# A change to a kernel

A Trainium2 kernel in raw Bass. Each change is traced through the code before it is run; then its result is given, and at the end why.

## The inputs

From the reference program:

~~~python
kernel_name = 'mk_gnn_resnorm_d2_gnn_r8_17d0fb'
~~~

The reference program's inputs, by name, type and shape:

~~~text
x: float32 [12500, 128]
src: int32 [400000]
dst: int32 [400000]
edge_attr_64: float32 [400000, 64]
edge_weight: float32 [400000]
L0_gnn_W_self1: float32 [128, 150]
L0_gnn_W_neigh1: float32 [128, 150]
L0_gnn_b1: float32 [150]
L0_gnn_W_self2: float32 [150, 128]
L0_gnn_W_neigh2: float32 [150, 128]
L0_gnn_b2: float32 [128]
L1_gnn_We1: float32 [64, 128]
L1_gnn_be1: float32 [128]
L1_gnn_We2: float32 [128, 128]
L1_gnn_be2: float32 [128]
L1_gnn_Wt: float32 [1, 128]
L1_gnn_bt: float32 [128]
L1_gnn_Wn1: float32 [256, 128]
L1_gnn_bn1: float32 [128]
L1_gnn_Wn2: float32 [128, 128]
L1_gnn_bn2: float32 [128]
~~~

## The kernel

This version passes the check below. Parts that the changes do not touch are left out, as marked.

~~~python
from contextlib import ExitStack
import concourse.bass as bass
from concourse import mybir
FP32 = mybir.dt.float32
BF16 = mybir.dt.bfloat16
I32 = mybir.dt.int32
ALU = mybir.AluOpType
ACT = mybir.ActivationFunctionType
AX = mybir.AxisListType
ds = bass.ds
P = 128
TILES = 5
GROUP = TILES * P
UNROLL = 5
WIN = 64
BLOCK = 500
SUB = 125
# ... lines 18 to 25 stand in the diff
def wait_for(eng, sem, count):
    if isinstance(count, int) and count < 1:
        return
    eng.wait_ge(sem, count)
def copy_rows(eng, out, in_, sem):
    for a, b in ((0, 112), (112, SUB)):
        eng.dma_start(out[a:b], in_[a:b]).then_inc(sem, 16)
def edge_sweep(eng, step, total, unroll, lag, peel=2):
    for i in range(peel):
        for q in range(unroll):
            step(i, q)
    with eng.Fori(peel, total // unroll) as i:
        for q in range(unroll):
            step(i, q)
    for q in range(lag):
        step(total // unroll + q // unroll, q % unroll)
def item(i, q, lag, unroll, total):
    if q < lag:
        i, q = i - 1, q + unroll
    n = i * unroll + q - lag
    if isinstance(n, int) and not 0 <= n < total:
        return None
    return n, i, q - lag
def node_sweep(eng, step, total, lag=0):
    peel = 9
    for n in range(peel):
        step(n, n % 2, n // 2)
    with eng.Fori(0, (total - peel) // 2) as i:
        for q in range(2):
            step(i * 2 + (peel + q), (peel + q) % 2, i + (peel + q) // 2)
    for n in range(total, total + lag):
        step(n, n % 2, n // 2)
def block_before(n, slot, turn, lag, total):
    m = n - lag
    if isinstance(m, int):
        return (m, m % 2, m // 2) if 0 <= m < total else None
    if lag % 2 == 0:
        return m, slot, turn - lag // 2
    return m, 1 - slot, turn - (lag + 1) // 2 + slot
def load_and_index(nc, m, d, t, sb, pb, sem):
    rows = m.E // SUB
    dst_i, src_i = sb("dst_i", [SUB, rows], I32), sb("src_i", [SUB, rows], I32)
    dst_f, src_f = dst_i[:].bitcast(FP32), src_i[:].bitcast(FP32)
    rest = sb("rest", [SUB, rows], FP32)
    parts = sb("parts", [SUB, 3, rows], BF16)
    wt_row = sb("wt_row", [1, P], FP32)
    wt_parts = sb("wt_parts", [1, 3, P], BF16)
    groups_row = rows // GROUP
    low = sb("low", [SUB, groups_row], FP32)
    span = sb("span", [SUB, groups_row], FP32)
# ... lines 76 to 83 stand in the diff
    dst_in, src_in, weight_in, params_in = sem("dst_in"), sem("src_in"), sem("weight_in"), sem("params_in")
    identity_ready, iota_ready, ones_ready = sem("identity_ready"), sem("iota_ready"), sem("ones_ready")
    dst_float, src_float, iota_float = sem("dst_float"), sem("src_float"), sem("iota_float")
    low_ready, part_cut, part_taken, wt_ready = sem("low_ready"), sem("part_cut"), sem("part_taken"), sem("wt_ready")
    low_stored, parts_stored, wt_stored = sem("low_stored"), sem("parts_stored"), sem("wt_stored")
    low_back, wt_back = sem("low_back"), sem("wt_back")
    flipped, even_copied, odd_copied = sem("flipped"), sem("even_copied"), sem("odd_copied")
    chain, pool_chain, iota_spread = sem("chain"), sem("pool_chain"), sem("iota_spread")
    flips = [(src, out, k, j) for src, out in ((src_f, t.src_idx), (dst_f, t.rel))
             for k in range(groups_row) for j in range(TILES)]
    def take_flip(copy, n):
        _, out, k, j = flips[n]
        return copy(out[:].rearrange("p (q k) j -> p q k j", k=groups_row)[:, :, k, j], flip[n % FLIPS][:, 0:SUB])
    with nc.Block() as block:
        @block.sync
        def _(sp):
            copy_rows(sp, src_i, d["src"].rearrange("(q r) -> q r", q=SUB), src_in)
            copy_rows(sp, dst_i, d["dst"].rearrange("(q r) -> q r", q=SUB), dst_in)
            copy_rows(sp, rest, d["edge_weight"].rearrange("(q r) -> q r", q=SUB), weight_in)
            sp.dma_start(wt_row[:], d["Wt"]).then_inc(weight_in, 16)
            sp.wait_ge(low_ready, 1)
            sp.dma_start(d["low"].rearrange("(q k) -> q k", q=SUB), low[:]).then_inc(low_stored, 16)
            sp.dma_start(d["span"].rearrange("(q k) -> q k", q=SUB), span[:]).then_inc(low_stored, 16)
            sp.wait_ge(low_stored, 32)
            sp.dma_start(t.fast_base[:], d["low"].partition_broadcast(P)).then_inc(low_back, 16)
# ... lines 109 to 121 left out
        def _(act):
            act.wait_ge(src_in, 32)
            nc.scalar.copy(src_f, src_i[:]).then_inc(src_float, 1)
            loads = [
                (t.We1[:], d["We1"]), (t.We2[:], d["We2"]), (t.Wm_x[:], d["Wm1"][0:P, :]), (t.Wm_e[:], d["Wm1"][P:2 * P, :]),
                (t.Wm2[:], d["Wm2"]), (t.Ws1[:], d["Ws1"]), (t.Wn1[:], d["Wn1"]),
                (t.Wn2a[:], d["Wn2"][0:P, :]), (t.Wn2b[:], d["Wn2"][P:m.H, :]),
                (t.Ws2a[:], d["Ws2"][0:P, :]), (t.Ws2b[:], d["Ws2"][P:m.H, :]),
# ... lines 130 to 132 left out
                (t.b2[:], d["b2"].partition_broadcast(P)), (t.bm1[:], d["bm1"].partition_broadcast(P)),
# ... lines 134 to 137 left out
            for n in range(0, len(flips), 2):
                act.wait_ge(flipped, n + 1)
                take_flip(nc.scalar.copy, n).then_inc(even_copied, 1)
            act.wait_ge(weight_in, 48)
            for c in range(3):
                if c > 0:
                    act.wait_ge(part_taken, c)
                nc.scalar.copy(parts[:, c, :], rest[:]).then_inc(part_cut, 1)
            act.wait_ge(params_in, 16 * len(loads))
        @block.gpsimd
        def _(pool):
            nc.gpsimd.memset(t.identity[:], 0.0).then_inc(pool_chain, 1)
            pool.wait_ge(pool_chain, 1)
# ... lines 151 to 157 stand in the diff
            nc.gpsimd.memset(t.zeros[:], 0.0).then_inc(ones_ready, 1)
            nc.gpsimd.memset(t.sums[:], 0.0).then_inc(ones_ready, 1)
        @block.vector
        def _(dve):
            done = [0]
            def then(ins):
                done[0] += 1
# ... lines 165 to 171 stand in the diff
                take_flip(nc.vector.tensor_copy, n).then_inc(odd_copied, 1)
            dve.wait_ge(dst_in, 32)
            nc.vector.tensor_copy(dst_f, dst_i[:]).then_inc(dst_float, 1)
            dve.wait_ge(dst_float, 1)
            by_group = dst_f.rearrange("q (k e) -> q k e", e=GROUP)
            then(nc.vector.tensor_reduce(low[:], by_group, axis=AX.X, op=ALU.min))
            then(nc.vector.tensor_reduce(span[:], by_group, axis=AX.X, op=ALU.max))
            nc.vector.tensor_tensor(span[:], span[:], low[:], ALU.subtract).then_inc(low_ready, 1)
            for n in range(len(flips) // 2 + (len(flips) // 2 + 1) % 2, len(flips), 2):
                dve.wait_ge(flipped, n + 1)
                take_flip(nc.vector.tensor_copy, n).then_inc(odd_copied, 1)
            dve.wait_ge(weight_in, 48)
            then(nc.vector.tensor_copy(wt_parts[:, 0, :], wt_row[:]))
            then(nc.vector.tensor_tensor(wt_row[:], wt_row[:], wt_parts[:, 0, :], ALU.subtract))
            then(nc.vector.tensor_copy(wt_parts[:, 1, :], wt_row[:]))
            then(nc.vector.tensor_tensor(wt_row[:], wt_row[:], wt_parts[:, 1, :], ALU.subtract))
            nc.vector.tensor_copy(wt_parts[:, 2, :], wt_row[:]).then_inc(wt_ready, 1)
            for c in range(2):
                dve.wait_ge(part_cut, c + 1)
                nc.vector.tensor_tensor(rest[:], rest[:], parts[:, c, :], ALU.subtract).then_inc(part_taken, 1)
            dve.wait_ge(low_back, 32)
            then(nc.vector.tensor_reduce(widest[:], span_all[:], axis=AX.X, op=ALU.max))
# ... lines 194 to 202 stand in the diff
            then(nc.vector.tensor_scalar(passes_f[:], is_slow[0:1, :], float(m.WINDOWS - 1), 1.0, ALU.mult, ALU.add))
            then(nc.vector.tensor_copy(t.passes[:], passes_f[:]))
            then(nc.vector.memset(t.base_now[:], 0.0))
            then(nc.vector.memset(t.slow_base[:], 0.0))
        @block.tensor
        def _(pe):
            pe.wait_ge(ones_ready, 2)
            pe.wait_ge(iota_float, 1)
            nc.tensor.matmul(t.iota_ps[:, 0:WIN], t.ones_row[:], iota_f[:], start=True, stop=True).then_inc(iota_spread, 1)
            pe.wait_ge(identity_ready, 1)
            pe.wait_ge(src_float, 1)
            for n, (source, _, k, j) in enumerate(flips):
# ... lines 215 to 218 left out
                nc.tensor.transpose(flip[n % FLIPS][:, 0:SUB],
                                    source.rearrange("q (k p j) -> q k j p", p=P, j=TILES)[:, k, j, :],
                                    t.identity[0:SUB, 0:SUB]).then_inc(flipped, 1)
            pe.wait_ge(iota_spread, 1)
def set_windows(nc, dve, m, t, chain, base_ready):
    done = [0]
    def then(ins):
        done[0] += 1
        ins.then_inc(chain, 1)
        dve.wait_ge(chain, done[0])
# ... lines 229 to 232 left out
    then(nc.vector.tensor_tensor(t.slow_base[:], t.slow_base[:], t.window_step[:], ALU.add))
    nc.vector.tensor_copy(t.base_int[:], t.base_next[0:1, :]).then_inc(base_ready, 1)
    dve.wait_ge(base_ready, 1)
def one_hot(nc, t, hot, g, slot):
    return nc.vector.tensor_tensor(
        hot[:, slot],
        t.iota_ps[:, 0:WIN].unsqueeze(1).to_broadcast([P, TILES, WIN]),
        t.rel[:, ds(g, 1), :].rearrange("p o j -> p (o j)").unsqueeze(2).to_broadcast([P, TILES, WIN]), ALU.is_equal)
def gather_groups(nc, pool, m, table, idx, rows, idx_loaded, sums_ready, gathers_started, rows_arrived):
    def step(i, q):
        g = i * UNROLL + q
        wait_for(pool, sums_ready, g - UNROLL + 1)
        pool.wait_ge(idx_loaded, g + 1)
        pool.sem_inc(gathers_started, 1)
        for j in range(TILES):
            nc.gpsimd.indirect_dma_start(
                out=rows[:, q, j, :], out_offset=None, in_=table,
                in_offset=bass.IndirectOffsetOnAxis(ap=idx[:, q, j:j + 1], axis=0)).then_inc(rows_arrived[q][j], 16)
    edge_sweep(pool, step, m.NG, UNROLL, 0)
    for slot in rows_arrived:
        for tile_arrived in slot:
            pool.wait_ge(tile_arrived, m.NG // UNROLL * 16)
def clear_counts(nc, sems, gathered=False):
    if gathered:
        nc.gpsimd.dma_reset()
    for s in sems:
# ... lines 259 to 269 stand in the diff
        with eng.Fori(1, m.PIECES) as k:
            for q in range(2 * UNROLL):
                fn(eng, k, q)
    with nc.Block() as block:
        @block.sync
# ... lines 275 to 282 stand in the diff
        def _(pe):
            every_piece(pe, side.tensor)
        @block.scalar
        def _(act):
# ... lines 287 to 299 stand in the diff
    dve.wait_ge(chain, k * 2 + 2)
    wait_for(dve, mean_used, k)
# ... lines 302 to 333 stand in the diff
            nc.tensor.matmul(p_hB, t.Wn1[:, P:m.H], mean[:], start=False, stop=True).then_inc(h_summed, 1)
# ... lines 335 to 352 stand in the diff
            nc.scalar.activation(hB[:], p_hB, ACT.Relu, bias=t.b1b[:, 0:1]).then_inc(h_ready, 1)
# ... lines 354 to 363 stand in the diff
    side.stored, side.count = stored, 32
# ... lines 365 to 376 stand in the diff
    moments_ready, std_ready, scale_ready = sem("moments_ready"), sem("std_ready"), sem("scale_ready")
# ... lines 378 to 443 stand in the diff
    side.sems = [own_in, chain, mean_ready, mean_flipped, u_ready, stats_ready, aggregate_started, moments_ready, std_ready,
                 scale_ready, normed_ready, twice_ready, x1_flipped, x1_copied, y_summed, y_ready, storing, stored]
    return side
def sum_neighbours(nc, m, d, t, table, count_degrees, nodes_step, sb, pb, sem):
    side = nodes_step(nc, m, d, t, sb, pb, sem)
    idx = sb("idx", [P, UNROLL, TILES], I32)
    rows = sb("rows", [P, UNROLL, TILES, P], FP32)
    hot = sb("hot", [P, UNROLL, TILES, WIN], FP32)
    bank = (0, 1, 0, 1, 2)
    win = [pb(f"win{b}", [P, 512], FP32) for b in range(3)]
    idx_loaded, gathers_started = sem("idx_loaded"), sem("gathers_started")
    rows_arrived = [[sem(f"rows_arrived{q}_{j}") for j in range(TILES)] for q in range(UNROLL)]
    hot_ready, sums_ready, window_added = sem("hot_ready"), sem("sums_ready"), sem("window_added")
    chain, base_ready = sem("chain"), sem("base_ready")
    sems = [idx_loaded, gathers_started, *[a for slot in rows_arrived for a in slot], hot_ready, sums_ready, window_added, chain, base_ready, *side.sems]
    def one_pass():
        with nc.Block() as block:
# ... lines 461 to 464 left out
            def _(act):
                def step(i, q):
                    now = item(i, q, 0, UNROLL, m.NG)
                    if now:
                        g, _, slot = now
                        wait_for(act, sums_ready, g - UNROLL + 1)
# ... lines 471 to 477 stand in the diff
                def step(i, q):
                    now = item(i, q, 0, UNROLL, m.NG)
                    if now:
                        g, _, slot = now
                        wait_for(dve, sums_ready, g - UNROLL + 1)
                        one_hot(nc, t, hot, g, slot).then_inc(hot_ready, 1)
                    late = item(i, q, 2, UNROLL, m.NG)
                    if late:
                        g, _, slot = late
                        base = dve.value_load(t.base_int[0:1, ds(g, 1)], min_val=0, max_val=m.N)
                        wait_for(dve, window_added, g)
                        dve.wait_ge(sums_ready, g + 1)
                        w = ds(base, WIN)
                        if count_degrees:
                            nc.vector.tensor_tensor(t.degree[:, w], t.degree[:, w], win[bank[slot]][:, WIN:2 * WIN], ALU.add)
                        nc.vector.tensor_tensor(t.sums[:, w], t.sums[:, w], win[bank[slot]][:, 0:WIN],
# ... lines 494 to 501 stand in the diff
                    now = item(i, q, 0, UNROLL, m.NG)
                    if now:
                        g = now[0]
                        wait_for(pe, window_added, g - 1)
                        pe.wait_ge(hot_ready, g + 1)
                        for j in range(TILES):
                            pe.wait_ge(rows_arrived[q][j], i * 16 + 16)
                        for j in range(TILES):
                            last = nc.tensor.matmul(win[bank[q]][:, 0:WIN], rows[:, q, j, :], hot[:, q, j, :],
                                                    start=j == 0, stop=j == TILES - 1)
                        if count_degrees:
                            for j in range(TILES):
                                last = nc.tensor.matmul(win[bank[q]][:, WIN:2 * WIN], t.ones[:], hot[:, q, j, :],
# ... lines 515 to 536 stand in the diff
    with nc.Fori(0, m.WINDOWS, fine * fine) as outer:
        with nc.If(outer < passes):
            with nc.Fori(0, fine * fine, fine) as middle:
                with nc.If(outer + middle < passes):
                    with nc.Fori(0, fine) as inner:
                        with nc.If(outer + middle + inner < passes):
                            one_pass()
def clear_sums(nc, m, d, t, tiles, degree_row, sb, pb, sem):
    width = m.N + WIN
    cuts = [0, width // 3, 2 * width // 3, width]
    degree_stored = sem("degree_stored")
    with nc.Block() as block:
# ... lines 549 to 558 left out
        def _(act):
            for tile in tiles:
                nc.scalar.copy(tile[:, cuts[2]:cuts[3]], t.zeros[:, 0:1].to_broadcast([P, cuts[3] - cuts[2]]))
        @block.sync
        def _(sp):
            if degree_row:
                sp.dma_start(d["degree"].rearrange("(o n) -> o n", o=1), t.degree[0:1, 0:m.N]).then_inc(degree_stored, 16)
# ... lines 566 to 570 left out
def norm_buffers(sb, sem):
    k = Names()
    k.u, k.normed = sb("u", [SUB, 2, NJ, P], FP32), sb("normed", [SUB, 2, NJ, P], FP32)
    k.stats, k.moments = sb("stats", [SUB, 2, NJ, 6], FP32), sb("moments", [SUB, 2, NJ, 2], FP32)
    k.std, k.scale = sb("std", [SUB, 2, NJ], FP32), sb("scale", [SUB, 2, NJ], FP32)
    k.u_ready, k.stats_ready, k.aggregates_started = sem("u_ready"), sem("stats_ready"), sem("aggregates_started")
    k.moments_ready, k.std_ready, k.scale_ready = sem("moments_ready"), sem("std_ready"), sem("scale_ready")
    k.normed_ready = sem("normed_ready")
    return k
def norm_moments(nc, dve, k, b, s):
    dve.wait_ge(k.u_ready, b + 1)
    for j in range(NJ):
        last = nc.vector.bn_stats(k.stats[:, s, j, :], k.u[:, s, j, :])
    last.then_inc(k.stats_ready, 1)
    dve.wait_ge(k.stats_ready, b + 1)
    dve.sem_inc(k.aggregates_started, 1)
    for j in range(NJ):
        last = nc.vector.bn_aggr(k.moments[:, s, j, :], k.stats[:, s, j, :])
    last.then_inc(k.moments_ready, 1)
def norm_std(nc, act, t, k, b, s):
    act.wait_ge(k.moments_ready, b + 1)
    nc.scalar.activation(k.std[:, s, :], k.moments[:, s, :, 1], ACT.Sqrt, bias=t.eps[0:SUB, 0:1]).then_inc(k.std_ready, 1)
def norm_apply(nc, dve, k, b, s):
    dve.wait_ge(k.std_ready, b + 1)
    nc.vector.reciprocal(k.scale[:, s, :], k.std[:, s, :]).then_inc(k.scale_ready, 1)
    dve.wait_ge(k.scale_ready, b + 1)
    for j in range(NJ):
        last = nc.vector.tensor_scalar(k.normed[:, s, j, :], k.u[:, s, j, :], k.moments[:, s, j, 0:1],
                                       k.scale[:, s, j:j + 1], ALU.subtract, ALU.mult)
    last.then_inc(k.normed_ready, 1)
def third_nodes(nc, m, d, t, sb, pb, sem):
    twice = sb("twice", [SUB, 2, NJ, P], FP32)
    degrees = sb("degrees", [1, 2, BLOCK], FP32)
    total = sb("total", [P, 2, NJ, SUB], FP32)
    p_out = [pb("p_out0", [P, 512], FP32), pb("p_out1", [P, 512], FP32)]
    k = norm_buffers(sb, sem)
    degrees_in = [sem("degrees_in0"), sem("degrees_in1")]
    twice_in, stored = [sem("twice_in0"), sem("twice_in1")], [sem("stored0"), sem("stored1")]
    total_ready, out_summed = sem("total_ready"), sem("out_summed")
    with nc.Block() as block:
        @block.sync
        def _(sp):
            def step(n, slot, turn):
                now = block_before(n, slot, turn, 0, m.NB)
                if now:
                    wait_for(sp, k.u_ready, n - 1)
# ... lines 617 to 619 left out
                late = block_before(n, slot, turn, 3, m.NB)
                if late:
                    b, s, _ = late
                    sp.wait_ge(k.normed_ready, b + 1)
                    copy_rows(sp, node_rows(d["out"], b), k.normed[:, s].rearrange("p j f -> p (j f)"), stored[s])
            node_sweep(sp, step, m.NB, 3)
            for slot in range(2):
                sp.wait_ge(stored[slot], 32 * ((m.NB + 1 - slot) // 2))
        @block.gpsimd
        def _(pool):
            def step(n, slot, turn):
                wait_for(pool, out_summed, n - 1)
# ... lines 632 to 635 left out
        def _(act):
            def step(n, slot, turn):
# ... lines 638 to 640 left out
        def _(pe):
            def step(n, slot, turn):
                pe.wait_ge(degrees_in[slot], turn * 16 + 16)
                pe.wait_ge(total_ready, n + 1)
                wait_for(pe, k.u_ready, n - 1)
                for j in range(NJ):
                    out = p_out[slot][0:SUB, j * P:(j + 1) * P]
                    nc.tensor.matmul(out, total[:, slot, j, :], t.Wm2[:], start=True, stop=False)
                    last = nc.tensor.matmul(out, degrees[:, slot].rearrange("o (p j) -> o j p", j=NJ)[:, j, :],
                                            t.bm2[0:1, :], start=False, stop=True)
                last.then_inc(out_summed, 1)
            node_sweep(pe, step, m.NB)
        @block.vector
        def _(dve):
            def step(n, slot, turn):
                now = block_before(n, slot, turn, 0, m.NB)
                if now:
                    b, s, use = now
                    dve.wait_ge(out_summed, b + 1)
                    dve.wait_ge(twice_in[s], use * 32 + 32)
                    wait_for(dve, k.normed_ready, b - 1)
                    nc.vector.tensor_tensor(k.u[:, s].rearrange("p j f -> p (j f)"), p_out[s][0:SUB, :],
                                            twice[:, s].rearrange("p j f -> p (j f)"), ALU.add).then_inc(k.u_ready, 1)
                    norm_moments(nc, dve, k, b, s)
                late = block_before(n, slot, turn, 1, m.NB)
                if late:
                    b, s, use = late
                    wait_for(dve, stored[s], use * 32)
                    norm_apply(nc, dve, k, b, s)
            node_sweep(dve, step, m.NB, 1)
def sum_messages(nc, m, d, t, sb, pb, sem):
    A = d["attr"].shape[1]
# ... lines 673 to 686 left out
    rows_arrived = [[sem(f"rows_arrived{q}_{j}") for j in range(TILES)] for q in range(UNROLL)]
    attr_arrived = [sem(f"attr_arrived{q}") for q in range(UNROLL)]
    when_arrived = [sem(f"when_arrived{q}") for q in range(UNROLL)]
    hot_ready, sums_ready, window_added = sem("hot_ready"), sem("sums_ready"), sem("window_added")
    chain, base_ready = sem("chain"), sem("base_ready")
# ... lines 692 to 706 left out
        k.c, k.buf, k.first = c, at % 2, at % 2 == 0
# ... lines 708 to 712 left out
    def one_pass():
        with nc.Block() as block:
# ... lines 715 to 718 left out
            def _(sp):
                def step(i, q):
                    g = i * UNROLL + q
                    wait_for(sp, attr_flipped, g * 2 - 2 * UNROLL + 2)
                    sp.dma_start(attr[:, q].rearrange("p j a -> p (j a)"),
                                 attr_d[ds(g, 1), :, :].rearrange("o p c -> (o p) c")).then_inc(attr_arrived[q], 16)
                    wait_for(sp, time_summed, g * 2 - 2 * UNROLL + 2)
# ... lines 726 to 731 left out
            def _(pe):
                def step(i, q):
# ... lines 734 to 744 left out
                    if k:
                        for j in range(k.t0, k.t1):
                            last = nc.tensor.transpose(p_attr[0:A, (j - k.t0) * P:(j - k.t0 + 1) * P], attr[:, k.slot, j, :],
                                                       t.identity[:])
                        last.then_inc(attr_flipped, 1)
# ... lines 750 to 761 left out
                    if k:
                        pe.wait_ge(gated_ready, k.c + 1)
                        wait_for(pe, msg_added, k.c)
                        for j in range(k.nt):
                            last = nc.tensor.matmul(p_msg[:, j * P:(j + 1) * P], gated[:, k.buf, j * P:(j + 1) * P], t.Wm_e[:],
                                                    start=True, stop=True)
                        last.then_inc(msg_summed, 1)
                    k = chunk(i, q, 6)
                    if k and k.first:
                        pe.wait_ge(msg_ready, k.c + 2)
                        pe.wait_ge(hot_ready, k.group + 1)
                        wait_for(pe, window_added, k.group if k.slot == 0 else k.group - 1)
                        for j in range(TILES):
                            last = nc.tensor.matmul(win[k.slot % 2][:, 0:WIN], rows[:, k.slot, j, :], hot[:, k.slot, j, :],
                                                    start=j == 0, stop=j == TILES - 1)
                        last.then_inc(sums_ready, 1)
                edge_sweep(pe, step, NC, CHUNKS, 7)
            @block.scalar
            def _(act):
                def step(i, q):
                    k = chunk(i, q, 0)
                    if k and k.first:
                        wait_for(act, msg_added, k.c - 2 * UNROLL + 2)
                        nc.scalar.copy(idx[:, k.slot, :], t.src_idx[:, ds(k.group, 1), :].rearrange("p o j -> p (o j)")
                                       ).then_inc(idx_loaded, 1)
                    if k:
                        act.wait_ge(attr_flipped, k.c + 1)
                        wait_for(act, hid_summed, k.c - 1)
                        nc.scalar.copy(attrT[:, k.buf, 0:k.w], p_attr[0:A, 0:k.w]).then_inc(attr_copied, 1)
# ... lines 791 to 809 left out
            def _(dve):
                set_windows(nc, dve, m, t, chain, base_ready)
                def step(i, q):
                    k = chunk(i, q, 2)
                    if k:
# ... lines 815 to 817 left out
                        nc.vector.scalar_tensor_tensor(gated[:, k.buf, 0:k.w], p_edge[:, 0:k.w], t.be2[:, 0:1],
                                                       gate[:, k.buf, 0:k.w], ALU.add, ALU.mult).then_inc(gated_ready, 1)
                    k = chunk(i, q, 3)
                    if k:
# ... lines 822 to 825 left out
                        nc.vector.tensor_tensor(at, p_msg[:, 0:k.w], at, ALU.add).then_inc(msg_added, 1)
                    k = chunk(i, q, 4)
                    if k and k.first:
                        wait_for(dve, sums_ready, k.group - UNROLL + 1)
                        one_hot(nc, t, hot, k.group, k.slot).then_inc(hot_ready, 1)
                    k = chunk(i, q, 7)
                    if k and k.first:
                        base = dve.value_load(t.base_int[0:1, ds(k.group, 1)], min_val=0, max_val=m.N)
                        wait_for(dve, window_added, k.group)
                        dve.wait_ge(sums_ready, k.group + 1)
                        w = ds(base, WIN)
                        nc.vector.tensor_tensor(t.sums[:, w], t.sums[:, w], win[k.slot % 2][:, 0:WIN],
                                                ALU.add).then_inc(window_added, 1)
                edge_sweep(dve, step, NC, CHUNKS, 8)
        clear_counts(nc, sems, gathered=True)
    all_passes(nc, m, t, one_pass)
def gnn(nc, d):
    m = Names()
    m.N, F = d["x"].shape
    m.E = d["src"].shape[0]
# ... lines 846 to 853 stand in the diff
    d["weight_parts"] = nc.dram_tensor("weight_parts", [3, m.E], BF16).ap()
    d["wt_parts"] = nc.dram_tensor("wt_parts_d", [3, P], BF16).ap()
    d["z"], d["own"], d["twice"], d["y"] = (nc.dram_tensor(n, [m.N, P], FP32).ap() for n in ("z_d", "own_d", "twice_d", "y_d"))
    with ExitStack() as whole:
        def run(tag, build, *args):
            with ExitStack() as part:
                sems = []
                def sem(name):
                    sems.append(part.enter_context(nc.semaphore(tag + name)))
                    return sems[-1]
                build(*args, lambda n, s, dt: part.enter_context(nc.sbuf_tensor(tag + n, s, dt)),
                      lambda n, s, dt: part.enter_context(nc.psum_tensor(tag + n, s, dt)), sem)
                clear_counts(nc, sems)
        def sb(name, shape, dt):
            return whole.enter_context(nc.sbuf_tensor(name, shape, dt))
        t = Names()
        t.rel = sb("rel", [P, m.NG, TILES], FP32)
# ... lines 871 to 876 stand in the diff
        t.ones, t.ones_row, t.eps = sb("ones", [P, P], FP32), sb("ones_row", [1, P], FP32), sb("eps", [P, 1], FP32)
        t.We1 = sb("We1", list(d["We1"].shape), FP32)
        t.We2, t.Wm_x, t.Wm_e, t.Wm2 = (sb(n, [P, P], FP32) for n in ("We2", "Wm_x", "Wm_e", "Wm2"))
        t.Ws1, t.Wn1 = sb("Ws1", [P, m.H], FP32), sb("Wn1", [P, m.H], FP32)
        t.Wn2a, t.Ws2a = sb("Wn2a", [P, P], FP32), sb("Ws2a", [P, P], FP32)
        t.Wn2b, t.Ws2b = sb("Wn2b", [m.H - P, P], FP32), sb("Ws2b", [m.H - P, P], FP32)
        t.b1a, t.b1b = sb("b1a", [P, 1], FP32), sb("b1b", [m.H - P, 1], FP32)
        t.be1, t.be2, t.bt = (sb(n, [P, 1], FP32) for n in ("be1", "be2", "bt"))
        t.b2, t.bm1, t.bm2 = (sb(n, [P, P], FP32) for n in ("b2", "bm1", "bm2"))
        t.Wt9 = sb("Wt9", [9, P], BF16)
        t.iota_ps = whole.enter_context(nc.psum_tensor("iota_ps", [P, 512], FP32))
        t.zeros = sb("zeros", [P, BLOCK], FP32)
        t.sums = sb("sums", [P, m.N + WIN], FP32)
        run("load_", load_and_index, nc, m, d, t)
        with nc.sbuf_tensor("degree", [P, m.N + WIN], FP32) as t.degree:
# ... lines 892 to 898 left out
INPUTS = {
    "x": "x", "src": "src", "dst": "dst", "edge_attr_64": "attr", "edge_weight": "edge_weight",
    "L0_gnn_W_self1": "Ws1", "L0_gnn_W_neigh1": "Wn1", "L0_gnn_b1": "b1",
    "L0_gnn_W_self2": "Ws2", "L0_gnn_W_neigh2": "Wn2", "L0_gnn_b2": "b2",
# ... lines 903 to 921 left out
~~~

## The check

Each version is built for the chip and then run in the instruction-level simulator with its race detector on. The run must end, and the outputs must be finite and agree with the reference within bounds. A version can fail by a data race, a semaphore race, a deadlock, NaN or inf, wrong values, a read of memory that it has not written, or a refusal by the build. The simulator fills memory that was never written with NaN and refuses most reads of bytes that still belong to an earlier tile.

## Change 1, to the kernel above

~~~diff
--- before.py
+++ after.py
@@ -18,8 +18,8 @@
 NJ = BLOCK // SUB
 CHUNKS = 2 * UNROLL
 CHUNK_TILES = ((0, 3), (3, 5))
-SIDE = 100
-PIECE_LAG = 2
+PARTS = 2
+PIECE = PARTS * P
 EPS = 1e-5
 class Names:
     pass
@@ -76,8 +76,10 @@
     span_all = sb("span_all", [P, m.NG], FP32)
     widest = sb("widest", [P, 1], FP32)
     is_slow, is_fast = sb("is_slow", [P, 1], FP32), sb("is_fast", [P, 1], FP32)
-    passes_f, again_f, deficit = (sb(n, [1, 1], FP32) for n in ("passes_f", "again_f", "deficit"))
-    pace_i, pace = sb("pace_i", [1, m.NG], I32), sb("pace", [1, m.NG], FP32)
+    passes_f, again_f, most = (sb(n, [1, 1], FP32) for n in ("passes_f", "again_f", "most"))
+    falls = sb("falls", [1, m.NG - 1], FP32)
+    start_f, steps, every_f = (sb(n, [1, m.PIECES], FP32) for n in ("start_f", "steps", "every_f"))
+    every_i = sb("every_i", [1, m.PIECES], I32)
     iota_i, iota_f = sb("iota_i", [1, WIN], I32), sb("iota_f", [1, WIN], FP32)
     FLIPS = 4
     flip = [pb(f"flip{n}", [P, 512], FP32) for n in range(FLIPS)]
@@ -151,7 +153,7 @@
             nc.gpsimd.affine_select(out=t.identity[:], in_=t.identity[:], compare_op=ALU.not_equal, fill=1.0,
                                     base=0, pattern=[[-1, P]], channel_multiplier=1).then_inc(identity_ready, 1)
             nc.gpsimd.iota(iota_i[:], pattern=[[1, WIN]], base=0, channel_multiplier=0).then_inc(iota_ready, 1)
-            nc.gpsimd.iota(pace_i[:], pattern=[[SIDE // UNROLL, m.NG]], base=0, channel_multiplier=0).then_inc(iota_ready, 1)
+            nc.gpsimd.iota(every_i[:], pattern=[[PIECE, m.PIECES]], base=0, channel_multiplier=0).then_inc(iota_ready, 1)
             nc.gpsimd.memset(t.ones[:], 1.0).then_inc(ones_ready, 1)
             nc.gpsimd.memset(t.ones_row[:], 1.0).then_inc(ones_ready, 1)
             nc.gpsimd.memset(t.eps[:], EPS).then_inc(ones_ready, 1)
@@ -165,7 +167,9 @@
                 ins.then_inc(chain, 1)
                 dve.wait_ge(chain, done[0])
             dve.wait_ge(iota_ready, 2)
-            nc.vector.tensor_copy(pace[:], pace_i[:])
+            then(nc.vector.tensor_copy(every_f[:], every_i[:]))
+            then(nc.vector.tensor_scalar(every_f[:], every_f[:], float(m.N - PIECE), None, ALU.min))
+            then(nc.vector.tensor_copy(t.every_start[:], every_f[:]))
             nc.vector.tensor_copy(iota_f[:], iota_i[:]).then_inc(iota_float, 1)
             for n in range(1, len(flips) // 2, 2):
                 dve.wait_ge(flipped, n + 1)
@@ -194,9 +198,18 @@
             then(nc.vector.tensor_scalar(is_slow[:], widest[:], float(WIN), None, ALU.is_ge))
             then(nc.vector.tensor_scalar(is_fast[:], widest[:], float(WIN), None, ALU.is_lt))
             then(nc.vector.tensor_scalar(t.window_step[:], is_slow[:], float(WIN), None, ALU.mult))
-            then(nc.vector.tensor_tensor(pace[:], pace[:], t.fast_base[0:1, :], ALU.subtract))
-            then(nc.vector.tensor_reduce(deficit[:], pace[:], axis=AX.X, op=ALU.max))
-            then(nc.vector.tensor_scalar(again_f[:], deficit[:], float(SIDE * (PIECE_LAG - 1)), None, ALU.is_gt))
+            then(nc.vector.memset(start_f[:, m.PIECES - 1:m.PIECES], float(m.N - PIECE)))
+            then(nc.vector.tensor_scalar(start_f[:, 0:m.PIECES - 1],
+                                         t.fast_base[0:1, :].rearrange("o (i q) -> o i q", q=UNROLL)[:, 1:, 0],
+                                         float(-PIECE), 0.0, ALU.add, ALU.max))
+            then(nc.vector.tensor_copy(t.piece_start[:], start_f[:]))
+            then(nc.vector.tensor_scalar(steps[:, 0:1], start_f[:, 0:1], 0.0, None, ALU.is_gt))
+            then(nc.vector.tensor_tensor(steps[:, 1:], start_f[:, 1:], start_f[:, 0:m.PIECES - 1], ALU.subtract))
+            then(nc.vector.tensor_scalar(steps[:, 1:], steps[:, 1:], float(PIECE), None, ALU.is_gt))
+            then(nc.vector.tensor_reduce(again_f[:], steps[:], axis=AX.X, op=ALU.max))
+            then(nc.vector.tensor_tensor(falls[:], t.fast_base[0:1, 0:m.NG - 1], t.fast_base[0:1, 1:], ALU.is_gt))
+            then(nc.vector.tensor_reduce(most[:], falls[:], axis=AX.X, op=ALU.max))
+            then(nc.vector.tensor_tensor(again_f[:], again_f[:], most[:], ALU.max))
             then(nc.vector.tensor_tensor(again_f[:], again_f[:], is_slow[0:1, :], ALU.max))
             then(nc.vector.tensor_copy(t.again[:], again_f[:]))
             then(nc.vector.tensor_scalar(t.fast_base[:], t.fast_base[:], is_fast[:, 0:1], None, ALU.mult))
@@ -259,11 +272,11 @@
         nc.gpsimd.sem_clear(s)
     nc.all_engine_barrier()
 def piece_steps(fn, eng, m, i, q):
-    for lag in (PIECE_LAG + 1, PIECE_LAG):
-        k = i - lag
+    for late in (1, 0):
+        k = i - 1 - late
         if not isinstance(k, int) or 0 <= k < m.PIECES:
-            fn(eng, k, q + (lag - PIECE_LAG) * UNROLL)
-def pieces_alone(nc, m, side):
+            fn(eng, k, q + late * UNROLL)
+def pieces_alone(nc, m, t, side):
     def every_piece(eng, fn):
         for q in range(2 * UNROLL):
             fn(eng, 0, q)
@@ -275,8 +288,8 @@
         def _(sp):
             def move(sp, k, q):
                 if q == 0:
-                    side.load(sp, k)
-                    side.store(sp, k)
+                    side.load(sp, k, t.every_start)
+                    side.store(sp, k, t.every_start)
             every_piece(sp, move)
             sp.wait_ge(side.stored, side.count * m.PIECES)
         @block.tensor
@@ -287,13 +300,17 @@
             every_piece(act, side.scalar)
         @block.vector
         def _(dve):
-            every_piece(dve, side.vector)
+            every_piece(dve, lambda dve, k, q: side.vector(dve, k, q, t.every_start))
         @block.gpsimd
         def _(pool):
             pool.wait_ge(side.stored, side.count * m.PIECES)
     clear_counts(nc, side.sems)
-def take_mean(nc, dve, t, k, inv, mean, chain, mean_used):
-    nodes = ds(k * SIDE, SIDE)
+def piece_start(eng, m, starts, k):
+    return eng.value_load(starts[0:1, ds(k, 1)], min_val=0, max_val=m.N - PIECE)
+def piece_rows(ap, first):
+    return ap[ds(first, PIECE), :].rearrange("(j p) f -> p j f", p=P)
+def take_mean(nc, dve, m, t, k, starts, inv, mean, chain, mean_used):
+    nodes = ds(piece_start(dve, m, starts, k), PIECE)
     nc.vector.tensor_scalar(inv[:], t.degree[:, nodes], 1.0, None, ALU.max).then_inc(chain, 1)
     dve.wait_ge(chain, k * 2 + 1)
     nc.vector.reciprocal(inv[:], inv[:]).then_inc(chain, 1)
@@ -302,32 +319,36 @@
     return nc.vector.tensor_tensor(mean[:], t.sums[:, nodes], inv[:], ALU.mult)
 def first_nodes(nc, m, d, t, sb, pb, sem):
     HB = m.H - P
-    x = sb("piece_x", [SIDE, P], FP32)
-    xT = sb("piece_xT", [P, SIDE], FP32)
-    inv, mean = sb("piece_inv", [P, SIDE], FP32), sb("piece_mean", [P, SIDE], FP32)
-    hA, hB = sb("piece_hA", [P, SIDE], FP32), sb("piece_hB", [HB, SIDE], FP32)
-    out = sb("piece_out", [SIDE, 2 * P], FP32)
-    p_in, p_out = pb("piece_p_in", [P, 512], FP32), pb("piece_p_out", [P, 512], FP32)
-    p_x, p_hA, p_hB = p_in[:, 0:SIDE], p_in[:, 128:128 + SIDE], p_in[0:HB, 256:256 + SIDE]
+    x = sb("piece_x", [P, PARTS, P], FP32)
+    xT = sb("piece_xT", [P, PIECE], FP32)
+    inv, mean = sb("piece_inv", [P, PIECE], FP32), sb("piece_mean", [P, PIECE], FP32)
+    hA, hB = sb("piece_hA", [P, PIECE], FP32), sb("piece_hB", [HB, PIECE], FP32)
+    z, own = sb("piece_z", [P, PARTS, P], FP32), sb("piece_own", [P, PARTS, P], FP32)
+    p_x, p_h, p_out = (pb(n, [P, 512], FP32) for n in ("piece_p_x", "piece_p_h", "piece_p_out"))
+    p_hA, p_hB = p_h[:, 0:PIECE], p_h[0:HB, PIECE:2 * PIECE]
     x_in, flipped, copied, chain = sem("x_in"), sem("x_flipped"), sem("x_copied"), sem("inv_chain")
     mean_ready, h_summed, h_ready = sem("mean_ready"), sem("h_summed"), sem("h_ready")
     out_summed, out_ready, storing, stored = sem("out_summed"), sem("out_ready"), sem("storing"), sem("stored")
-    def load(sp, k):
+    def load(sp, k, starts):
         wait_for(sp, flipped, k)
-        sp.dma_start(x[:], d["x"][ds(k * SIDE, SIDE), :]).then_inc(x_in, 16)
-    def store(sp, k):
+        sp.dma_start(x[:], piece_rows(d["x"], piece_start(sp, m, starts, k))).then_inc(x_in, 16)
+    def store(sp, k, starts):
         sp.wait_ge(out_ready, k + 1)
         sp.sem_inc(storing, 1)
-        sp.dma_start(d["z"][ds(k * SIDE, SIDE), :], out[:, 0:P]).then_inc(stored, 16)
-        sp.dma_start(d["own"][ds(k * SIDE, SIDE), :], out[:, P:2 * P]).then_inc(stored, 16)
+        first = piece_start(sp, m, starts, k)
+        sp.dma_start(piece_rows(d["z"], first), z[:]).then_inc(stored, 16)
+        sp.dma_start(piece_rows(d["own"], first), own[:]).then_inc(stored, 16)
     def tensor(pe, k, q):
         if q == 1:
             pe.wait_ge(x_in, k * 16 + 16)
-            wait_for(pe, h_ready, k)
-            nc.tensor.transpose(p_x, x[:], t.identity[0:SIDE, 0:SIDE]).then_inc(flipped, 1)
+            wait_for(pe, copied, k)
+            for j in range(PARTS):
+                last = nc.tensor.transpose(p_x[:, j * P:(j + 1) * P], x[:, j, :], t.identity[:])
+            last.then_inc(flipped, 1)
         if q == 3:
             pe.wait_ge(copied, k + 1)
             pe.wait_ge(mean_ready, k + 1)
+            wait_for(pe, h_ready, k)
             nc.tensor.matmul(p_hA, t.Ws1[:, 0:P], xT[:], start=True, stop=False)
             nc.tensor.matmul(p_hA, t.Wn1[:, 0:P], mean[:], start=False, stop=True)
             nc.tensor.matmul(p_hB, t.Ws1[:, P:m.H], xT[:], start=True, stop=False)
@@ -335,18 +356,21 @@
         if q == 6:
             pe.wait_ge(h_ready, k + 1)
             wait_for(pe, out_ready, k)
-            z, own = p_out[0:SIDE, 0:P], p_out[0:SIDE, P:2 * P]
-            nc.tensor.matmul(z, hA[:], t.Wn2a[:], start=True, stop=False)
-            nc.tensor.matmul(z, hB[:], t.Wn2b[:], start=False, stop=True)
-            nc.tensor.matmul(own, hA[:], t.Ws2a[:], start=True, stop=False)
-            nc.tensor.matmul(own, hB[:], t.Ws2b[:], start=False, stop=False)
-            nc.tensor.matmul(own, xT[:], t.identity[:], start=False, stop=False)
-            nc.tensor.matmul(own, t.ones_row[:, 0:SIDE], t.b2[0:1, :], start=False, stop=True).then_inc(out_summed, 1)
+            for j in range(PARTS):
+                part = slice(j * P, (j + 1) * P)
+                p_z, p_own = p_out[:, part], p_out[:, PIECE + j * P:PIECE + (j + 1) * P]
+                nc.tensor.matmul(p_z, hA[:, part], t.Wn2a[:], start=True, stop=False)
+                nc.tensor.matmul(p_z, hB[:, part], t.Wn2b[:], start=False, stop=True)
+                nc.tensor.matmul(p_own, hA[:, part], t.Ws2a[:], start=True, stop=False)
+                nc.tensor.matmul(p_own, hB[:, part], t.Ws2b[:], start=False, stop=False)
+                nc.tensor.matmul(p_own, xT[:, part], t.identity[:], start=False, stop=False)
+                last = nc.tensor.matmul(p_own, t.ones_row[:], t.b2[0:1, :], start=False, stop=True)
+            last.then_inc(out_summed, 1)
     def scalar(act, k, q):
         if q == 2:
             act.wait_ge(flipped, k + 1)
             wait_for(act, out_summed, k)
-            nc.scalar.copy(xT[:], p_x).then_inc(copied, 1)
+            nc.scalar.copy(xT[:], p_x[:, 0:PIECE]).then_inc(copied, 1)
         if q == 4:
             act.wait_ge(h_summed, k + 1)
             nc.scalar.activation(hA[:], p_hA, ACT.Relu, bias=t.b1a[:, 0:1])
@@ -354,10 +378,11 @@
         if q == 7:
             act.wait_ge(out_summed, k + 1)
             wait_for(act, stored, k * 32)
-            nc.scalar.copy(out[:], p_out[0:SIDE, 0:2 * P]).then_inc(out_ready, 1)
-    def vector(dve, k, q):
+            nc.scalar.copy(z[:].rearrange("p j f -> p (j f)"), p_out[:, 0:PIECE])
+            nc.scalar.copy(own[:].rearrange("p j f -> p (j f)"), p_out[:, PIECE:2 * PIECE]).then_inc(out_ready, 1)
+    def vector(dve, k, q, starts):
         if q == 2:
-            take_mean(nc, dve, t, k, inv, mean, chain, h_summed).then_inc(mean_ready, 1)
+            take_mean(nc, dve, m, t, k, starts, inv, mean, chain, h_summed).then_inc(mean_ready, 1)
             dve.wait_ge(mean_ready, k + 1)
     side = Names()
     side.load, side.store, side.tensor, side.scalar, side.vector = load, store, tensor, scalar, vector
@@ -365,12 +390,12 @@
     side.sems = [x_in, flipped, copied, chain, mean_ready, h_summed, h_ready, out_summed, out_ready, storing, stored]
     return side
 def second_nodes(nc, m, d, t, sb, pb, sem):
-    own, u, normed = (sb(n, [SIDE, P], FP32) for n in ("piece_own", "piece_u", "piece_normed"))
-    inv, mean = sb("piece_inv", [P, SIDE], FP32), sb("piece_mean", [P, SIDE], FP32)
-    stats, moments = sb("piece_stats", [SIDE, 6], FP32), sb("piece_moments", [SIDE, 2], FP32)
-    std, scale = sb("piece_std", [SIDE, 1], FP32), sb("piece_scale", [SIDE, 1], FP32)
-    x1T = sb("piece_x1T", [P, SIDE], FP32)
-    twice, y = sb("piece_twice", [SIDE, P], FP32), sb("piece_y", [SIDE, P], FP32)
+    own, u, normed = (sb(n, [P, PARTS, P], FP32) for n in ("piece_own", "piece_u", "piece_normed"))
+    inv, mean = sb("piece_inv", [P, PIECE], FP32), sb("piece_mean", [P, PIECE], FP32)
+    stats, moments = sb("piece_stats", [P, PARTS, 6], FP32), sb("piece_moments", [P, PARTS, 2], FP32)
+    std, scale = sb("piece_std", [P, PARTS], FP32), sb("piece_scale", [P, PARTS], FP32)
+    x1T = sb("piece_x1T", [P, PIECE], FP32)
+    twice, y = sb("piece_twice", [P, PARTS, P], FP32), sb("piece_y", [P, PARTS, P], FP32)
     p_mean, p_x1, p_y = (pb(n, [P, 512], FP32) for n in ("piece_p_mean", "piece_p_x1", "piece_p_y"))
     own_in, chain, mean_ready, mean_flipped = sem("own_in"), sem("inv_chain"), sem("mean_ready"), sem("mean_flipped")
     u_ready, stats_ready, aggregate_started = sem("u_ready"), sem("stats_ready"), sem("aggregate_started")
@@ -378,66 +403,80 @@
     normed_ready, twice_ready = sem("normed_ready"), sem("twice_ready")
     x1_flipped, x1_copied, y_summed, y_ready = sem("x1_flipped"), sem("x1_copied"), sem("y_summed"), sem("y_ready")
     storing, stored = sem("storing"), sem("stored")
-    def load(sp, k):
+    def load(sp, k, starts):
         wait_for(sp, u_ready, k)
-        sp.dma_start(own[:], d["own"][ds(k * SIDE, SIDE), :]).then_inc(own_in, 16)
-    def store(sp, k):
+        sp.dma_start(own[:], piece_rows(d["own"], piece_start(sp, m, starts, k))).then_inc(own_in, 16)
+    def store(sp, k, starts):
         sp.wait_ge(y_ready, k + 1)
         sp.wait_ge(twice_ready, k + 1)
         sp.sem_inc(storing, 1)
-        sp.dma_start(d["twice"][ds(k * SIDE, SIDE), :], twice[:]).then_inc(stored, 16)
-        sp.dma_start(d["y"][ds(k * SIDE, SIDE), :], y[:]).then_inc(stored, 16)
+        first = piece_start(sp, m, starts, k)
+        sp.dma_start(piece_rows(d["twice"], first), twice[:]).then_inc(stored, 16)
+        sp.dma_start(piece_rows(d["y"], first), y[:]).then_inc(stored, 16)
     def tensor(pe, k, q):
         if q == 3:
             pe.wait_ge(mean_ready, k + 1)
             wait_for(pe, u_ready, k)
-            nc.tensor.transpose(p_mean[0:SIDE, 0:P], mean[:], t.identity[:]).then_inc(mean_flipped, 1)
+            for j in range(PARTS):
+                last = nc.tensor.transpose(p_mean[:, j * P:(j + 1) * P], mean[:, j * P:(j + 1) * P], t.identity[:])
+            last.then_inc(mean_flipped, 1)
         if q == 6:
             pe.wait_ge(normed_ready, k + 1)
             wait_for(pe, x1_copied, k)
-            nc.tensor.transpose(p_x1[:, 0:SIDE], normed[:], t.identity[0:SIDE, 0:SIDE]).then_inc(x1_flipped, 1)
+            for j in range(PARTS):
+                last = nc.tensor.transpose(p_x1[:, j * P:(j + 1) * P], normed[:, j, :], t.identity[:])
+            last.then_inc(x1_flipped, 1)
         if q == 8:
             pe.wait_ge(x1_copied, k + 1)
             wait_for(pe, y_ready, k)
-            nc.tensor.matmul(p_y[0:SIDE, 0:P], x1T[:], t.Wm_x[:], start=True, stop=False)
-            nc.tensor.matmul(p_y[0:SIDE, 0:P], t.ones_row[:, 0:SIDE], t.bm1[0:1, :], start=False, stop=True
-                             ).then_inc(y_summed, 1)
+            for j in range(PARTS):
+                part = slice(j * P, (j + 1) * P)
+                nc.tensor.matmul(p_y[:, part], x1T[:, part], t.Wm_x[:], start=True, stop=False)
+                last = nc.tensor.matmul(p_y[:, part], t.ones_row[:], t.bm1[0:1, :], start=False, stop=True)
+            last.then_inc(y_summed, 1)
     def scalar(act, k, q):
         if q == 4:
             act.wait_ge(moments_ready, k + 1)
-            nc.scalar.activation(std[:], moments[:, 1:2], ACT.Sqrt, bias=t.eps[0:SIDE, 0:1]).then_inc(std_ready, 1)
+            nc.scalar.activation(std[:], moments[:, :, 1], ACT.Sqrt, bias=t.eps[:, 0:1]).then_inc(std_ready, 1)
         if q == 7:
             act.wait_ge(normed_ready, k + 1)
             wait_for(act, stored, k * 32)
             nc.scalar.mul(twice[:], normed[:], 2.0).then_inc(twice_ready, 1)
             act.wait_ge(x1_flipped, k + 1)
             wait_for(act, y_summed, k)
-            nc.scalar.copy(x1T[:], p_x1[:, 0:SIDE]).then_inc(x1_copied, 1)
+            nc.scalar.copy(x1T[:], p_x1[:, 0:PIECE]).then_inc(x1_copied, 1)
         if q == 9:
             act.wait_ge(y_summed, k + 1)
-            nc.scalar.copy(y[:], p_y[0:SIDE, 0:P]).then_inc(y_ready, 1)
-    def vector(dve, k, q):
+            nc.scalar.copy(y[:].rearrange("p j f -> p (j f)"), p_y[:, 0:PIECE]).then_inc(y_ready, 1)
+    def vector(dve, k, q, starts):
         if q == 2:
-            take_mean(nc, dve, t, k, inv, mean, chain, mean_flipped).then_inc(mean_ready, 1)
+            take_mean(nc, dve, m, t, k, starts, inv, mean, chain, mean_flipped).then_inc(mean_ready, 1)
             dve.wait_ge(mean_ready, k + 1)
         if q == 5:
             dve.wait_ge(own_in, k * 16 + 16)
             dve.wait_ge(mean_flipped, k + 1)
             wait_for(dve, normed_ready, k)
-            nc.vector.tensor_tensor(u[:], p_mean[0:SIDE, 0:P], own[:], ALU.add).then_inc(u_ready, 1)
+            nc.vector.tensor_tensor(u[:].rearrange("p j f -> p (j f)"), p_mean[:, 0:PIECE],
+                                    own[:].rearrange("p j f -> p (j f)"), ALU.add).then_inc(u_ready, 1)
             dve.wait_ge(u_ready, k + 1)
-            nc.vector.bn_stats(stats[:], u[:]).then_inc(stats_ready, 1)
+            for j in range(PARTS):
+                last = nc.vector.bn_stats(stats[:, j, :], u[:, j, :])
+            last.then_inc(stats_ready, 1)
             dve.wait_ge(stats_ready, k + 1)
             dve.sem_inc(aggregate_started, 1)
-            nc.vector.bn_aggr(moments[:], stats[:]).then_inc(moments_ready, 1)
+            for j in range(PARTS):
+                last = nc.vector.bn_aggr(moments[:, j, :], stats[:, j, :])
+            last.then_inc(moments_ready, 1)
         if q == 6:
             dve.wait_ge(std_ready, k + 1)
             nc.vector.reciprocal(scale[:], std[:]).then_inc(scale_ready, 1)
             dve.wait_ge(scale_ready, k + 1)
             wait_for(dve, twice_ready, k)
             wait_for(dve, x1_flipped, k)
-            nc.vector.tensor_scalar(normed[:], u[:], moments[:, 0:1], scale[:, 0:1], ALU.subtract, ALU.mult
-                                    ).then_inc(normed_ready, 1)
+            for j in range(PARTS):
+                last = nc.vector.tensor_scalar(normed[:, j, :], u[:, j, :], moments[:, j, 0:1], scale[:, j:j + 1],
+                                               ALU.subtract, ALU.mult)
+            last.then_inc(normed_ready, 1)
     side = Names()
     side.load, side.store, side.tensor, side.scalar, side.vector = load, store, tensor, scalar, vector
     side.stored, side.count = stored, 32
@@ -471,7 +510,7 @@
                         nc.scalar.copy(idx[:, slot, :], t.src_idx[:, ds(g, 1), :].rearrange("p o j -> p (o j)")
                                        ).then_inc(idx_loaded, 1)
                     piece_steps(side.scalar, act, m, i - 1, q)
-                edge_sweep(act, step, m.NG, UNROLL, (PIECE_LAG + 3) * UNROLL, PIECE_LAG + 3)
+                edge_sweep(act, step, m.NG, UNROLL, 3 * UNROLL, 4)
             @block.vector
             def _(dve):
                 set_windows(nc, dve, m, t, chain, base_ready)
@@ -494,8 +533,8 @@
                                                 ALU.add).then_inc(window_added, 1)
                     if q == 2:
                         dve.wait_ge(window_added, min(i * UNROLL + 1, m.NG) if isinstance(i, int) else i * UNROLL + 1)
-                    piece_steps(side.vector, dve, m, i, q)
-                edge_sweep(dve, step, m.NG, UNROLL, (PIECE_LAG + 2) * UNROLL, PIECE_LAG + 2)
+                    piece_steps(lambda dve, k, s: side.vector(dve, k, s, t.piece_start), dve, m, i, q)
+                edge_sweep(dve, step, m.NG, UNROLL, 2 * UNROLL, 3)
             @block.tensor
             def _(pe):
                 def step(i, q):
@@ -515,22 +554,22 @@
                                                         start=j == 0, stop=j == TILES - 1)
                         last.then_inc(sums_ready, 1)
                     piece_steps(side.tensor, pe, m, i, q)
-                edge_sweep(pe, step, m.NG, UNROLL, (PIECE_LAG + 2) * UNROLL, PIECE_LAG + 2)
+                edge_sweep(pe, step, m.NG, UNROLL, 2 * UNROLL, 3)
             @block.sync
             def _(sp):
-                side.load(sp, 0)
-                side.load(sp, 1)
-                side.store(sp, 0)
+                side.load(sp, 0, t.piece_start)
+                side.load(sp, 1, t.piece_start)
+                side.store(sp, 0, t.piece_start)
                 with sp.Fori(2, m.PIECES) as k:
-                    side.load(sp, k)
-                    side.store(sp, k - 1)
-                side.store(sp, m.PIECES - 1)
+                    side.load(sp, k, t.piece_start)
+                    side.store(sp, k - 1, t.piece_start)
+                side.store(sp, m.PIECES - 1, t.piece_start)
                 sp.wait_ge(side.stored, side.count * m.PIECES)
         clear_counts(nc, sems, gathered=True)
     all_passes(nc, m, t, one_pass)
     again = nc.values_load(t.again[0:1, 0:1], min_val=0, max_val=1)
     with nc.If(again > 0):
-        pieces_alone(nc, m, side)
+        pieces_alone(nc, m, t, side)
 def all_passes(nc, m, t, one_pass):
     passes = nc.values_load(t.passes[0:1, 0:1], min_val=1, max_val=m.WINDOWS)
     fine = -(-round(m.WINDOWS ** (1 / 3) * 100) // 100)
@@ -846,8 +885,9 @@
     m.H = d["Ws1"].shape[1]
     m.NG = m.E // GROUP
     m.NB = m.N // BLOCK
-    assert F == P and m.NG * GROUP == m.E and m.NG % UNROLL == 0 and m.NB * BLOCK == m.N and m.E % (SUB * GROUP) == 0 and m.NG // UNROLL * SIDE == m.N
-    m.PIECES = m.N // SIDE
+    assert F == P and m.NG * GROUP == m.E and m.NG % UNROLL == 0 and m.NB * BLOCK == m.N and m.E % (SUB * GROUP) == 0
+    m.PIECES = m.NG // UNROLL
+    assert m.PIECES * PIECE >= m.N
     m.WINDOWS = -(-m.N // WIN)
     d["low"], d["span"] = (nc.dram_tensor(n, [m.NG], FP32).ap() for n in ("group_low", "group_span"))
     d["degree"] = nc.dram_tensor("degree_d", [m.N], FP32).ap()
@@ -871,6 +911,7 @@
         t.src_idx = sb("src_idx", [P, m.NG, TILES], I32)
         t.fast_base, t.base_now, t.base_next = (sb(n, [P, m.NG], FP32) for n in ("fast_base", "base_now", "base_next"))
         t.base_int = sb("base_int", [1, m.NG], I32)
+        t.piece_start, t.every_start = sb("piece_start", [1, m.PIECES], I32), sb("every_start", [1, m.PIECES], I32)
         t.passes, t.again = sb("passes", [1, 1], I32), sb("again", [1, 1], I32)
         t.slow_base, t.window_step = sb("slow_base", [P, 1], FP32), sb("window_step", [P, 1], FP32)
         t.identity = sb("identity", [P, P], FP32)
~~~

### Trace

1. The diff, in order.
- Constants: `SIDE`/`PIECE_LAG` give way to `PARTS = 2`, `PIECE = 256`.
- `load_and_index`: `pace`, `pace_i`, `deficit` go; `most`, `falls`, `start_f`, `steps`, `every_f`, `every_i` come, with a new iota, the DVE chain for `t.every_start`, `t.piece_start`, and `t.again`.
- `piece_steps`: k is i-1 and i-2, not i-2 and i-3. `pieces_alone` gets `t` and passes `t.every_start`.
- `piece_start`, `piece_rows`, `take_mean`: the start is a register loaded from a table.
- `first_nodes`: 256-node buffers, `z`/`own` split, banks `piece_p_x`, `piece_p_h`, `piece_p_out`, and moved `copied`/`h_ready` waits.
- `second_nodes`: the same widening with j loops.
- `sum_neighbours`: new peels, tails and SP arguments.
- `gnn`: `m.PIECES = m.NG // UNROLL`, asserts, two `[1, PIECES]` I32 tables.

2. Sizes. The removed assert gave NG//5*100 = N, so an illustrative N = 10000 means NG = 500 and PIECES = 100. The new assert asks 25600 >= 10000. PIECES is the same count as before.

3. Start tables: are they written before they are read? `every_f` is copied, clamped to N-256 and copied into `t.every_start`, each inside `then`, which waits on `chain`. `start_f` gets its last element by memset. Its first 99 come from `fast_base` viewed as (i q), `[:, 1:, 0]`, which is 99 elements against `0:PIECES-1`. `t.piece_start` is copied under `then`. The DVE has already waited for `low_back` 32. The iota count stays 2, matching `iota_ready`. `fast_base` is multiplied by `is_fast` only afterwards. All are SBUF operands on VectorE. Both tables are complete before the load block ends.

4. Bounds. A low value is at most N-1, so a start lies in 0..N-257 and the last is N-256. `value_load(... max_val=m.N - PIECE)` holds. A 256-row slice fits both N DRAM rows and the N+64 columns of `sums`.

5. Are the sums complete when a piece is taken? At DVE step i, q=2, the add for group 5i has been issued and `dve.wait_ge(window_added, i*5+1)` follows. Piece k=i-1 starts at base[5i]-256 and ends at base[5i]. With rising bases, later groups touch only columns from base[5i] on. Trip i=1: k=0, base about 100, start clamped to 0, rows 100..255 still incomplete. Trip i=2: base about 200, start 0. i=3: base about 300, start 44. Each piece rewrites what its predecessor left unfinished. Tail i=100: the adds at q=0,1 are groups 498 and 499, the wait is min(501, 500) = 500, then k=99 takes N-256..N.

6. Can a gap between pieces escape `again`? `steps` compares starts. After an unclamped piece that is exact coverage. After a clamped one it is not: base 100 then base 500 gives starts 0 and 244, difference 244, no flag, yet rows 100..243 stay incomplete. That needs a jump above 256 where the average advance is 100 nodes per five groups. `falls` catches unsorted groups, `is_slow` wide ones. This hole is real but needs strongly uneven destinations near node 0; the drawing of inputs is not printed.

7. Trip counts. DVE and PE peel 3, so the loop begins with k=2 and k=1, no negative register. The tail of 10 slots has i=100 (k=99, and k=98 late) and i=101 (k=99 late, k=100 skipped). ACT uses i-1 with peel 4: loop k=2,1; tail i=100,101,102 ends with k=99 late. Every k in 0..99 gets q=0..9 once.

8. Deadlock from running a piece one iteration earlier? PE q=3 of piece k stands at step (k+1,3), after group 5k+8, so `sums_ready` reaches 5k+9. It needs `copied` k+1, from ACT step (k+2,2), whose `idx` copy for group 5k+12 asks `sums_ready` 5k+8. That is met. ACT's earlier slot there, q=7 of k-1, needs `out_summed` k, made at PE (k+1,1). PE q=1 of k needs `load(k)`, behind `store(k-2)`, behind ACT (k+1,2), which asks `sums_ready` 5k+3. PE has done group 5k+6.

9. New `wait_for(pe, h_ready, k)` at q=3: it needs ACT (k+1,4), with `idx` for group 5k+9 asking 5k+5, and `h_summed` k from PE (k,3). No cycle. In the second layer, DVE q=6 of k at (k+2,1) needs `std_ready` from ACT (k+2,4), asking `sums_ready` 5k+10. PE can reach that, since of the DVE group 5k+9 needs only one-hot 5k+9 and `window_added` 5k+8, both issued. PE q=8 at (k+2,3) needs ACT (k+3,2), asking 5k+13, and group 5k+13 gives 5k+14. It proceeds.

10. PSUM. `win` takes 3 banks, the piece 3, `iota_ps` 1: 7 of 8. `p_x` is rewritten after `copied` k, `p_h` after `h_ready` k, `p_out` after `out_ready` k. In `p_h` and `p_out` each start=True follows a finished group. By the Trainium skill's PSUM page such a start clears bits and not data over its bank, so finished results survive. Each output is 128 or 256 fp32 inside one 512-column bank.

11. First-layer buffers. `xT` and `hA`/`hB` are rewritten after ACT waited `out_summed` k at q=2; `mean` after `h_summed` k. Does `out_ready`, attached only to the `own` copy, cover `z`? Both copies are on ScalarE, whose queue the Trainium skill's PSUM page calls strict FIFO, and the increment fires on completion of the later one. The `hA`/`hB` activations use the same arrangement. Before either copy ACT waits `stored` k*32.

12. DRAM: pieces now overlap, so do stores k and k+1 race on `z` or `y`? Same-queue DMA gives these two writes no order. Store k+1 waits `out_ready` k+2, set by ACT after `wait_for(act, stored, (k+1)*32)`, the full count of store k. The second layer has that wait before `twice`, and store waits `twice_ready` and `y_ready`. Ordered. `own` is only read there. Gathers read `x`, then `z`, neither written in its own phase.

13. DVE neighbours. `dve.wait_ge(mean_ready, k + 1)` precedes the next window add, closing its overwrite of `sums`. `moments` is rewritten after `normed_ready` k; `u` likewise; `stats` behind `std_ready`; `normed` behind `twice_ready` and `x1_flipped`. In the j loops the slices are disjoint and the last carries the increment.

14. Shapes. `piece_rows` gives [128, 2, 128] on DRAM against [P, PARTS, P], partitions leading in SBUF. `moments[:, :, 1]` is [128, 2] like `std`. Transposes are 128x128 with the full identity. A first-layer side takes 8 one-KiB buffers, a growth of a few KiB; the total is not formed here.

15. `pieces_alone`: starts 0, 256, ... then N-256 repeated. Repeats rewrite equal values, ordered as in step 12.

16. Weighing. No fault certain on every schedule appears. The riskiest new access is the overlapping DRAM stores, closed by `wait_for(act, stored, k * 32)`; next is the early read of `sums`, closed by the `window_added` wait. What remains is step 6's hole, needing unusual data, and unseen SBUF room. The forecast is a pass.

Verdict before the run: it passes the check (chance of passing: 84 in 100).

### Result

The version passed the check.

## Why change 1 passed

A near version failed with a data race:

~~~text
RaceCondition: Single-core race (core 0)
READ(degree) without proper synchronization with prior op WRITE(degree) which is DVE instruction #88, but this READ is only synchronized with DVE instructions through #86.
Prior Instruction I-1175 : DVE TensorTensor out=[dt.float32@degree_set:R[DVE_tmp_1178][[12564, 128], [1, 64]]] in=[dt.float32@degree_set:R[DVE_tmp_1178][[12564, 128], [1, 64]], dt.float32@sum_x_win0_set+64:[[512, 128], [1, 64]]] op=AluOpType.add 
[cut]
~~~

From that version to this one:

~~~diff
--- before.py
+++ after.py
@@ -533,5 +533,5 @@
                                                 ALU.add).then_inc(window_added, 1)
                     if q == 2:
-                        wait_for(dve, window_added, i * UNROLL)
+                        dve.wait_ge(window_added, min(i * UNROLL + 1, m.NG) if isinstance(i, int) else i * UNROLL + 1)
                     piece_steps(lambda dve, k, s: side.vector(dve, k, s, t.piece_start), dve, m, i, q)
                 edge_sweep(dve, step, m.NG, UNROLL, 2 * UNROLL, 3)
~~~

The weakest place is the DVE's read of `t.degree` and `t.sums` in `take_mean`, straight after a window add. At `q == 2` the lag of 2 means the add for group 5i has just been issued. `float(-PIECE), 0.0, ALU.add, ALU.max` clamps early starts to 0, so while base[5i] is below 256 the 256-column read overlaps that add's 64 columns. The last piece starts at N-256, and by then no group is left.

`dve.wait_ge(window_added, min(i * UNROLL + 1, m.NG) if isinstance(i, int) else i * UNROLL + 1)` covers that add. The near version waited for `i * UNROLL`, one add fewer. Its message reports a READ of `degree` against a DVE add into `degree`, instruction #88, with synchronisation only through #86. The reader is likely the first `tensor_scalar` of `take_mean` for a clamped piece; the message does not print it.

The deciding rule comes from the message: a read must be synchronised with the prior write even on one engine. The skill's VectorE page agrees, saying that the DRAIN does not make a same-engine read-after-write safe. The wait also stands in the earlier passing kernel.

Overlapping DRAM stores are kept apart by `wait_for(act, stored, k * 32)`. No run without that wait is shown.

On a chip. No chip run of this version is shown, and a pass in the simulator leaves that open.

The trace in hindsight. The forecast was right. Step 5 decided it: it put the add of group 5i before the `q == 2` wait, counted that wait as 5i+1, and noted that piece 0 is clamped to 0 with later rows incomplete. Step 16 ranked this read second, behind the DRAM stores, though the near version's race lies here.

Step 2 took N = 10000 as an illustration. The message's 12564 columns are N + 64, so that version has N = 12500, hence NG = 625 and PIECES = 125; no argument changes. The pass settles for these inputs the deadlock, shape and SBUF-space doubts. Step 6's hole in `again` (starts 0 and 244 leave rows 100..243 stale) remains in the passing version for uneven destinations, not run.

To carry over. When a change lets a VectorE piece read a data-dependent or clamped range of an accumulator, count the adds already issued at that point and check that the wait covers the last one that can overlap the range.
